# A change to a kernel

A Trainium2 kernel in raw Bass for eight cores. Each change is traced through the code before it is run; then its result is given, and at the end why.

## The inputs

From the reference program:

~~~python
kernel_name = 'mk_xattn_ffn_d2_seqx_r8_2c94a7'
~~~

The reference program's inputs, by name, type and shape, before any split over the cores:

~~~text
x: float32 [32, 128, 128]
ctx_1024: float32 [32, 128, 128]
L0_xattn_Wq: float32 [128, 128]
L0_xattn_bq: float32 [128]
L0_xattn_Wk: float32 [128, 128]
L0_xattn_bk: float32 [128]
L0_xattn_Wv: float32 [128, 128]
L0_xattn_bv: float32 [128]
L0_xattn_Wo: float32 [128, 128]
L0_xattn_bo: float32 [128]
L0_ffn_clip_x: float32 [1]
L0_ffn_clip_down: float32 [1]
L0_ffn_w_gate: float32 [352, 128]
L0_ffn_w_up: float32 [352, 128]
L0_ffn_w_down: float32 [128, 352]
L1_xattn_Wq: float32 [128, 128]
L1_xattn_Wk: float32 [128, 128]
L1_xattn_Wv: float32 [128, 128]
L1_xattn_bv: float32 [128]
L1_xattn_Wo: float32 [128, 128]
L1_xattn_bo: float32 [128]
L1_ffn_gate_w: float32 [16, 128]
L1_ffn_expert_bias: float32 [16]
L1_ffn_w1: float32 [16, 128, 128]
L1_ffn_w2: float32 [16, 128, 128]
L1_ffn_w3: float32 [16, 128, 128]
L1_ffn_sw1: float32 [128, 128]
L1_ffn_sw2: float32 [128, 128]
L1_ffn_sw3: float32 [128, 128]
~~~

## The kernel

This version passes the check below. Parts that the changes do not touch are left out, as marked.

~~~python
from contextlib import ExitStack, contextmanager
import concourse.bass as bass
from concourse import mybir
F32 = mybir.dt.float32
F16 = mybir.dt.float16
BF16 = mybir.dt.bfloat16
ALU = mybir.AluOpType
ACT = mybir.ActivationFunctionType
AX = mybir.AxisListType
P = 128
B = 32
S = 128
D = 128
H = 16
DK = D // H
HG = 4
NG = H // HG
CB = 4
CT = CB * S
# ... lines 20 to 22 left out
OB = B // CORES
# ... lines 24 to 27 left out
E = 16
TOPK = 4
R = HG * DK
# ... lines 31 to 39 left out
PACKED = P + 8 * D + 6 + HG
# ... lines 41 to 51 left out
def build(nc, x, ctxT, w, consts, outT):
    ds = bass.ds
    with ExitStack() as top:
        def sb(name, shape, dt=F32):
            return top.enter_context(nc.sbuf_tensor(name, shape, dt))
        def sem(name):
            return top.enter_context(nc.semaphore(name))
# ... lines 59 to 74 left out
        head_mask = columns[:, 6:6 + HG]
        packedb = sb("packedb", [P, P + 2 * HG * P], BF16)
        identb = packedb[:, 0:P]
        maskS, maskT = packedb[:, P:P + HG * P], packedb[:, P + HG * P:]
# ... lines 79 to 82 left out
        HL = sb("HL", [P, 2, 4, CT], F16)
        KD = sb("KD", [P, 2, HG, CT], F16)
        QDW = sb("QDW", [P, 2, NG * HG * CT // 2])
        QD = [QDW[:, u, :].bitcast(F16).rearrange("p (g h t) -> p g h t", g=NG, h=HG) for u in range(2)]
# ... lines 87 to 90 left out
        EXPERTS = E + 1
        n_w = EXPERTS * D
        w_hi, w_lo = (sb(f"experts_{part}", [P, 3 * n_w], F16) for part in ("hi", "lo"))
        SEL = sb("SEL", [2 * E, E, P], F16)
        GW = sb("GW", [P, E])
        EB = sb("EB", [P, E])
        sel_col = sb("sel_col", [2 * E, E])
        PS = top.enter_context(nc.psum_tensor("PS", [P, 8 * 512], F32))
        bank = [PS[:, n * 512:(n + 1) * 512] for n in range(8)]
        def chunk_root(dve, moments, b, step):
# ... lines 101 to 103 left out
            nc.vector.tensor_tensor(NWS[:, :], RSTD[:, :], RSTD[:, :], ALU.mult).then_inc(step, 1)
            dve.wait_ge(step, 3)
            nc.vector.tensor_tensor(NWS[:, :], NWS[:, :], VAR[:, :], ALU.mult).then_inc(step, 1)
            dve.wait_ge(step, 4)
            nc.vector.tensor_scalar(NWS[:, :], NWS[:, :], -0.5, 1.5, ALU.mult, ALU.add).then_inc(step, 1)
            dve.wait_ge(step, 5)
            nc.vector.tensor_tensor(RSTD[:, :], NWS[:, :], RSTD[:, :], ALU.mult).then_inc(step, 1)
# ... lines 111 to 114 left out
        q_hi, q_lo, k_hi, k_lo = range(4)
        RING_V = 3
        V_SLOT1 = NC % RING_V
        def k_stores(scratch, u):
            rows = scratch.rearrange("(m n d) t -> m d n t", n=3, d=DK)
            return [(rows[:, :, n, :], HL[:, u, part, :]) for n, part in ((0, k_hi), (2, k_hi), (1, k_lo))]
        def q_stores(scratch, u):
            rows = scratch.rearrange("(m n d) t -> m d n t", n=3, d=DK)
            return [(rows[:, :, n, :], HL[:, u, part, :]) for n, part in ((0, q_hi), (1, q_hi), (2, q_lo))]
        def k_loads(scratch, u):
            return [(KP[u][0:MROW, :, :], scratch.rearrange("(g r) t -> r g t", g=NG))]
        def q_loads(scratch, u):
            rows = scratch.rearrange("(g h r) t -> h r g t", g=NG, h=HG)
            step = MROW // HG
            return [(QD[u][step * h:step * (h + 1), :, h, :], rows[h]) for h in range(HG)]
        K_PIECE, V_PIECE, XT_PIECE, Q_PIECE = range(4)
# ... lines 131 to 133 left out
        def layer(L):
# ... lines 135 to 137 left out
            chunks = nb // CB
            TL = 3 if first else OB
            if first:
                PIECES = [(4 * c + p - (5 if c else 9), c, p) for c in range(chunks) for p in range(4)]
                PIECES += [(4 * chunks + p - 5, chunks, p) for p in (K_PIECE, V_PIECE)]
            else:
                PIECES = [(-2, 0, XT_PIECE), (-1, 0, Q_PIECE)]
            order = {(c, p): n for n, (_, c, p) in enumerate(PIECES)}
# ... lines 146 to 148 left out
            LOWS = [(c, p) for _, c, p in PIECES if p in (K_PIECE, Q_PIECE)]
            low_order = {cp: n for n, cp in enumerate(LOWS)}
# ... lines 151 to 154 left out
            LAST = nb + TL + 3
            def max_bank(b, half):
                if not first and (b, half) == (nb - 1, 1):
                    return 4
                return 2 * half if b < TL else 0
            def piece_bank(c, p):
                if first and (c, p) == (1, V_PIECE):
                    return bank[6]
                return bank[(0, 1, 6, 5)[p]] if first and c == 0 else bank[5]
            def q_slot(c):
                return c % 2
            def v_slot(c):
                return c % RING_V if first else V_SLOT1
            with ExitStack() as own:
                def osb(name, shape, dt=F32):
                    return own.enter_context(nc.sbuf_tensor(f"{name}{L}", shape, dt))
                XN = osb("XN", [P, 2, CB, D])
                XNT = osb("XNT", [P, 2, CT])
                PT = osb("PT", [P, 2, NG, HG * S])
                OT = osb("OT", [P, 2, 2 * S])
                M = osb("M", [P, 2, H])
                MT = osb("MT", [H, 2, S], F16)
                REC = osb("REC", [P, 2, H])
                OQ = osb("OQ", [P, 2, D])
                OF = osb("OF", [P, 2, S])
# ... lines 180 to 191 stand in the diff
                stored_q = [sem(f"q_stored{u}_{t}") for u in range(2)]
                prob_in = [sem(f"probs_operands_loaded{u}_{t}") for u in range(2)]
                s_mm, maxed = sem(f"scores_ready_{t}"), sem(f"maxima_taken_{t}")
                m_turned, m_kept = sem(f"maxima_turned_{t}"), sem(f"maxima_kept_{t}")
                m_in = [sem(f"maxima_row_loaded{u}_{t}") for u in range(2)]
                st_mm, exped = sem(f"scores_T_ready_{t}"), sem(f"probs_ready_{t}")
                pv, ot_kept, turned = sem(f"pv_done_{t}"), sem(f"out_T_kept_{t}"), sem(f"out_turned_{t}")
                recd, normed = sem(f"denominators_inverted_{t}"), sem(f"out_normalised_{t}")
                of_turned, of_kept = sem(f"out_F_turned_{t}"), sem(f"out_F_kept_{t}")
                proj, added = sem(f"out_projected_{t}"), sem(f"residual_added_{t}")
                otz = sem(f"out_bank_zeroed_{t}")
                root = sem(f"own_root_{t}")
                NPROB = (1 if first else 0) + HG
                def wait(eng, semaphore, value):
                    if value > 0:
                        eng.wait_ge(semaphore, value)
                def alive(b):
                    return 0 <= b < nb
                def late(s):
                    return not first and s == nb
                with nc.Block() as block:
                    @block.sync
                    def _(sp):
                        def load_ctx(c):
                            if c >= 2:
                                sp.wait_ge(piece_mm, order[c - 2, V_PIECE] + 1)
                            col = c % NC
                            sp.dma_start(CX[:, c % 2, :], ctxT[:, col * CT:(col + 1) * CT]).then_inc(cx_in[c % 2], 16)
                        def store(c, piece, stores, done):
                            sp.wait_ge(kept, order[c, piece] + 1)
                            for n, (dst, src) in enumerate(stores):
                                if n == len(stores) - 1:
                                    sp.wait_ge(low, low_order[c, piece] + 1)
                                sp.dma_start(dst, src).then_inc(done, 16)
                        def store_k(c):
                            store(c, K_PIECE, k_stores(k_scratch[c % 2], q_slot(c)), stored_k[c % 2])
                        def store_q(c):
                            store(c, Q_PIECE, q_stores(q_scratch[c % 2], q_slot(c)), stored_q[c % 2])
                        def load_k(c):
                            u = q_slot(c)
# ... lines 232 to 238 left out
                        def load_q(c):
                            u = q_slot(c)
# ... lines 241 to 247 left out
                        def store_maxima(b):
                            u, tok = q_slot(b // CB), slice(b % CB * S, (b % CB + 1) * S)
# ... lines 250 to 258 left out
                        for s in range(START, LAST):
                            for c in range(chunks + first):
# ... lines 261 to 264 left out
                                if first and c < chunks:
# ... lines 266 to 274 left out
                            if alive(s - 1):
# ... lines 276 to 279 left out
                        if first:
                            load_k(chunks)
                            u = q_slot(chunks)
                            sp.wait_ge(prob_in[u], 16 * (NPROB * (chunks // 2) + 1))
                    @block.gpsimd
                    def _(pool):
# ... lines 286 to 290 left out
                        def normalise(which, moments, aggregated, c, out, done):
# ... lines 292 to 294 left out
                            v, r = NWT[:, which, 0, :], NWT[:, which, 1, :]
                            pool.wait_ge(aggregated, (c + 1) * CB)
                            link(nc.gpsimd.tensor_tensor(v, var, CONST[:, 0, :], ALU.add))
                            link(nc.gpsimd.tensor_tensor(r, v, CONST[:, 1, :], ALU.pow))
                            link(nc.gpsimd.tensor_tensor(v, v, r, ALU.mult))
                            link(nc.gpsimd.tensor_tensor(v, v, r, ALU.mult))
                            link(nc.gpsimd.tensor_tensor(v, v, CONST[:, 1, :], ALU.mult))
                            link(nc.gpsimd.tensor_tensor(v, v, CONST[:, 2, :], ALU.add))
                            link(nc.gpsimd.tensor_tensor(r, r, v, ALU.mult))
                            link(nc.gpsimd.tensor_tensor(out, X[:, b, :], mean.unsqueeze(2).to_broadcast(full), ALU.subtract))
                            nc.gpsimd.tensor_tensor(out, out, r.unsqueeze(2).to_broadcast(full), ALU.mult).then_inc(done, 1)
                        def normalise_in(c):
                            if c >= 2:
                                pool.wait_ge(piece_mm, order[c - 2, XT_PIECE] + 1)
                            pool.wait_ge(xn0, c)
                            normalise(0, MV0, agg0, c, XN[:, c % 2], xn0)
                        def normalise_out(c):
                            normalise(1, MV1, agg1, c, XOWN[:, :, :] if c == 0 else X[:, c * CB:(c + 1) * CB, :], xn1)
                        def add_bias(c):
                            if first and c == 0:
                                pool.wait_ge(biases_made, 1)
                            pool.wait_ge(xn0, c + 1 if first else OB)
# ... lines 317 to 336 stand in the diff
                                if s == -3:
                                    nc.gpsimd.memset(QDW[:, 1, :], 0.0).then_inc(zeroed[1], 1)
                                for c in range(chunks):
                                    if c > 0 and s == 4 * c - 8:
                                        normalise_in(c)
                                    if s == 4 * c - 2:
# ... lines 343 to 357 stand in the diff
                            n = order[c, p]
                            u = q_slot(c)
                            out = piece_bank(c, p)
                            if not first or n >= 4 and (c, p) != (1, V_PIECE):
                                wait(pe, kept, n)
                                wait(pe, low, sum(order[cp] < n for cp in LOWS))
                            if first and (c, p) == (1, V_PIECE):
                                pe.wait_ge(kept, order[0, XT_PIECE] + 1)
                            if p == XT_PIECE:
                                for j in range(CB):
                                    pe.wait_ge(xn0, c + 1 if first else j + 1)
                                    ins = nc.tensor.transpose(out[:, j * S:(j + 1) * S], XN[:, u, j, :], identf)
                            weights = 1 if not first or c == chunks else 0
                            if p == K_PIECE:
                                pe.wait_ge(cx_in[u], 16 * (c // 2 + 1))
                                ins = nc.tensor.matmul(out[:, :], WK[:, weights, :], CX[:, u, :], start=True, stop=True)
                            if p == V_PIECE:
                                for j in range(CB):
                                    ins = nc.tensor.matmul(out[:, j * D:(j + 1) * D], CX[:, u, j * S:(j + 1) * S],
                                                           WV[:, weights, :], start=True, stop=True)
                            if p == Q_PIECE:
                                pe.wait_ge(kept, order[c, XT_PIECE] + 1)
                                ins = nc.tensor.matmul(out[:, :], WQ[:, weights, :], XNT[:, u, :], start=True, stop=True)
                            ins.then_inc(piece_mm, 1)
                        def scores(b, half):
                            c = b // CB
                            u, tok = q_slot(c), slice(b % CB * S, (b % CB + 1) * S)
                            at = max_bank(b, half)
                            if at < 4:
                                wait(pe, maxed, 2 * b + half - (1 if b < TL else 0))
                            else:
                                pe.wait_ge(kept, len(PIECES))
                                pe.wait_ge(low, len(LOWS))
                            for k in range(2):
                                if not first:
                                    nc.tensor.matmul(bank[at + k], identb, maskS, start=True, stop=False)
                            if half == 0 and b % CB == 0:
                                pe.wait_ge(kept, order[c, Q_PIECE] + 1)
                                if first:
                                    pe.wait_ge(spread, c + 1)
                            for k in range(2):
                                rows = slice(R * (2 * half + k), R * (2 * half + k + 1))
                                ins = nc.tensor.matmul(bank[at + k], HL[rows, u, q_hi, tok], KD[rows, u, :, tok],
                                                       start=first, stop=True, tile_position=(rows.start, 0))
                            ins.then_inc(s_mm, 1)
                        def scores_T(b, g):
                            c = b // CB
                            u, tok = q_slot(c), slice(b % CB * S, (b % CB + 1) * S)
                            if g == 0 and b == 0:
                                pe.wait_ge(maxed, 2 * TL if first else 2 * (nb - 1))
                            wait(pe, exped, b * NG + g - 1)
                            if not first:
                                nc.tensor.matmul(bank[2 + g % 2], identb, maskT, start=True, stop=False)
                            if g == 0:
                                if b % CB == 0:
                                    pe.wait_ge(prob_in[u], 16 * NPROB * (c // 2 + 1))
                                pe.wait_ge(m_in[b % 2], 16 * (b // 2 + 1))
                            nc.tensor.matmul(bank[2 + g % 2], KP[u][0:MROW + 1, g, tok], QD[u][0:MROW + 1, g, :, tok],
                                             start=first, stop=True).then_inc(st_mm, 1)
                        def turn_maxima(b):
                            pe.wait_ge(maxed, 2 * b + 2)
                            wait(pe, m_kept, b)
                            wait(pe, normed, b - TL)
                            if first and b == 0:
                                pe.wait_ge(kept, order[1, V_PIECE] + 1)
                            nc.tensor.transpose(bank[6][0:H, 0:S], M[:, b % 2, :], identf).then_inc(m_turned, 1)
                        def product_v(b):
# ... lines 425 to 427 left out
                            for half in range(2):
                                pe.wait_ge(exped, b * NG + 2 * half + 2)
                                for j in range(2):
                                    for c in range(HG):
                                        n = NP * half + 2 * c + j
                                        values = VR[:, v_slot(b // CB), b % CB].rearrange("p h v -> p (h v)")
                                        start = (n - j) * VS + j * VW
                                        ins = nc.tensor.matmul(bank[4][32 * c:32 * c + VS, half * S:(half + 1) * S],
                                                               values[:, start:start + VS],
                                                               PT[:, b % 2, n // HG, n % HG * S:(n % HG + 1) * S],
                                                               start=j == 0, stop=j == 1, tile_position=(0, 32 * c))
                                ins.then_inc(pv, 1)
                        def turn_out(b):
                            pe.wait_ge(ot_kept, b + 1)
                            wait(pe, m_kept, min(b + TL + 1, nb))
                            wait(pe, normed, b)
                            for half in range(2):
                                ins = nc.tensor.transpose(bank[6][:, half * S:(half + 1) * S],
                                                          OT[:, b % 2, half * S:(half + 1) * S], identf)
# ... lines 447 to 470 left out
                        for s in range(START, LAST):
                            t_, o = s - TL, s - TL - 1
                            if alive(s):
                                scores(s, 0)
                            if first and 0 <= s < TL:
                                warm(WARM_FILL)
                            if alive(t_):
                                scores_T(t_, 0)
                            if alive(o - 2):
                                project_out(o - 2)
                            if alive(t_):
                                scores_T(t_, 1)
                            if alive(s - 1) and not late(s):
                                turn_maxima(s - 1)
                            if alive(o):
                                product_v(o)
                            if alive(s):
                                scores(s, 1)
                            if alive(t_):
                                scores_T(t_, 2)
                            if first and 0 <= s < TL:
# ... lines 492 to 496 left out
                            if first and s == LAST - 1:
                                pe.wait_ge(maxed, 2 * nb)
                                pe.wait_ge(kept, len(PIECES))
                                pe.wait_ge(low, len(LOWS))
# ... lines 501 to 503 left out
                            if alive(t_):
                                scores_T(t_, 3)
                            if alive(o - 1):
                                turn_normed(o - 1)
                            if alive(o):
                                turn_out(o)
                    @block.scalar
                    def _(act):
                        def keep_piece(c, p):
                            u = q_slot(c)
                            weights = 1 if not first or c == chunks else 0
                            act.wait_ge(piece_mm, order[c, p] + 1)
# ... lines 516 to 518 left out
                            if p in (K_PIECE, Q_PIECE):
                                part, bias = (k_hi, 1) if p == K_PIECE else (q_hi, 0)
                                if first and c >= 2:
                                    if p == K_PIECE:
                                        act.wait_ge(stored_k[u], 48 * (c // 2))
                                        act.wait_ge(spread, c - 1)
                                    else:
                                        act.wait_ge(stored_q[u], 48 * (c // 2))
                                        act.wait_ge(s_mm, 2 * (c - 1) * CB)
                                ins = nc.scalar.activation(HL[:, u, part, :], src, ACT.Identity,
                                                           bias=bqk[:, weights, bias:bias + 1])
                            if p == V_PIECE:
# ... lines 531 to 534 left out
                                slot = V_SLOT1 if c == chunks else v_slot(c)
                                ins = nc.scalar.copy(VR[:, slot, :, :, 0:DK].rearrange("p b h d -> p (b h) d"),
                                                     src.rearrange("p (m d) -> p m d", d=DK))
                            ins.then_inc(kept, 1)
# ... lines 539 to 550 left out
                        def keep_out_F(b):
                            act.wait_ge(of_turned, b + 1)
                            wait(act, proj, b - 1)
                            nc.scalar.copy(OF[:, b % 2, :], bank[7][:, 0:S]).then_inc(of_kept, 1)
# ... lines 555 to 559 left out
                            act.wait_ge(const_made, 1)
                            nc.scalar.activation(SIG[:, 0:1], onesf[:, 0:1], ACT.Exp)
                        for s in range(START, LAST):
                            t_, o = s - TL, s - TL - 1
                            if first and s == -5:
                                nc.scalar.activation(QDW[:, 0, :], onesf[:, 0:1].to_broadcast([P, NG * HG * CT // 2]),
                                                     ACT.Copy, scale=0.0).then_inc(zeroed[0], 1)
                            if alive(t_):
                                probs(t_, 0)
                                probs(t_, 1)
                            if alive(s - 1) and not late(s):
                                keep_maxima(s - 1)
                            if alive(o):
                                keep_out_T(o)
                            if alive(t_):
                                probs(t_, 2)
                            if late(s):
                                keep_maxima(s - 1)
                            for c, p in at_step.get(s, []):
                                keep_piece(c, p)
                            if first and s == 2:
                                act.wait_ge(biases_mm, 1)
# ... lines 582 to 591 stand in the diff
                    def _(dve):
                        def stats_in(b):
                            if b % CB == 0:
                                dve.wait_ge(x_in[b // CB], 16)
                            nc.vector.bn_stats(STATS[:, 0, b, :], X[:, b, :]).then_inc(st0, 1)
                        def moments_in(b):
                            dve.wait_ge(st0, b + 1)
                            nc.vector.bn_aggr(MV0[:, b, :], STATS[:, 0, b, :]).then_inc(agg0, 1)
                        def make_low(c, p):
                            weights = 1 if not first or c == chunks else 0
                            u = q_slot(c)
                            part, bias = (k_hi, 1) if p == K_PIECE else (q_hi, 0)
# ... lines 604 to 618 stand in the diff
                            out = bank[6][:, 0:2 * S].rearrange("p (h v) -> p h v", v=HV)
                            nc.vector.reciprocal(REC[:, b % 2, :].unsqueeze(2), out[:, :, DK:DK + 1]).then_inc(recd, 1)
                            dve.wait_ge(recd, b + 1)
                            nc.vector.tensor_tensor(OQ[:, b % 2, :].rearrange("p (h d) -> p h d", d=DK), out[:, :, 0:DK],
                                                    REC[:, b % 2, :].unsqueeze(2).to_broadcast([P, H, DK]),
                                                    ALU.mult).then_inc(normed, 1)
                        def maxima(b, half):
                            if half == 0:
                                wait(dve, m_turned, b - 1)
                            dve.wait_ge(s_mm, 2 * b + half + 1)
                            at = 512 * max_bank(b, half)
                            nc.vector.tensor_reduce(M[:, b % 2, 2 * HG * half:2 * HG * (half + 1)],
                                                    PS[:, at:at + 1024].rearrange("p (h t) -> p h t", t=S),
                                                    AX.X, ALU.max).then_inc(maxed, 1)
                        def residual(b):
                            if b % CB == 0:
                                dve.wait_ge(biased, b // CB + 1)
                            dve.wait_ge(proj, b + 1)
                            nc.vector.tensor_tensor(X[:, b, :], bank[7][:, S:S + D], X[:, b, :], ALU.add).then_inc(added, 1)
                        def stats_out(b):
                            dve.wait_ge(added, b + 1)
                            nc.vector.bn_stats(STATS[:, 1, b, :], X[:, b, :]).then_inc(st1, 1)
# ... lines 641 to 649 left out
                        def normalise_own():
                            chunk_root(dve, MV0, 0, root)
                            for b in range(OB):
                                ins = nc.vector.tensor_scalar(XN[:, 0, b, :], X[:, b, :], MEAN[:, b:b + 1],
                                                              RSTD[:, b:b + 1], ALU.subtract, ALU.mult)
# ... lines 655 to 660 left out
                        for s in range(START, LAST):
                            o = s - TL - 1
                            if first and s == START + OB:
                                prepare_biases(dve)
                            if s == (START + OB if first else nb):
                                wait(dve, maxed, 0 if first else 2 * nb)
                                nc.vector.memset(bank[4][:, 0:2 * S], 0.0).then_inc(otz, 1)
                            if alive(o - 1):
                                normalise(o - 1)
                            if alive(s):
                                maxima(s, 0)
                            if alive(o - 2):
                                residual(o - 2)
                            for b in stats_step.get(s, []):
                                stats_in(b)
                            if alive(o - 2):
                                stats_out(o - 2)
                            if alive(s):
                                maxima(s, 1)
                            for b in stats_step.get(s, []):
                                moments_in(b)
                                if b == OB - 1:
                                    dve.wait_ge(agg0, OB)
# ... lines 684 to 692 stand in the diff
                            if first:
                                for weight_step in weight_steps[2 * max(s - WEIGHTS_FROM, 0):2 * max(s + 1 - WEIGHTS_FROM, 0)]:
                                    weight_step()
                                for c in range(chunks - 1):
                                    if s == 4 * c + CB + TL + 6:
                                        chunk_max(c)
                        if first:
                            for weight_step in weight_steps[2 * (LAST - WEIGHTS_FROM):]:
                                weight_step()
                            for c in range(chunks - 1):
                                if 4 * c + CB + TL + 6 >= LAST:
                                    chunk_max(c)
                            c = chunks - 1
                            dve.wait_ge(agg1, nb)
                            chunk_root(dve, MV1, c * CB, last_root)
                            dve.wait_ge(xn1, chunks - 1)
                            for b in range(c * CB, nb):
                                ins = nc.vector.tensor_scalar(X[:, b, :], X[:, b, :], MEAN[:, b - c * CB:b - c * CB + 1],
                                                              RSTD[:, b - c * CB:b - c * CB + 1], ALU.subtract, ALU.mult)
                            ins.then_inc(xn1, 1)
                            chunk_max(c)
        SIG = sb("SIG", [P, 2])
# ... lines 715 to 753 left out
        def prepare_biases(dve):
            dve.wait_ge(packed_in, 16 * len(packed_loads))
            for L in range(2):
                ins = nc.vector.tensor_scalar(BVW[:, L, :], identf, 0.0, bvc[:, L:L + 1], ALU.mult, ALU.add)
# ... lines 758 to 761 left out
        def prepare_biases(dve):
            dve.wait_ge(packed_in, 16 * len(packed_loads))
            for L in range(2):
                ins = nc.vector.tensor_scalar(BVW[:, L, :], identf, 0.0, bvc[:, L:L + 1], ALU.mult, ALU.add)
# ... lines 766 to 778 left out
        def ffn_weights_vector(dve):
# ... lines 780 to 791 left out
            def scales():
                linked()
                link(nc.vector.tensor_scalar(SW[:, :], SW[:, :], 1.0 / QMAX, None, ALU.mult))
# ... lines 795 to 797 left out
            def round_tiles(k):
                def stage():
                    linked()
                    for m in range(k * NI, (k + 1) * NI):
                        rows = WR[0:ROWS[m % NI], m, :]
                        ins = nc.vector.tensor_scalar(rows, rows, ISW[0:ROWS[m % NI], m:m + 1], MAGIC, ALU.mult, ALU.add)
                    link(ins)
                return stage
            def round_down():
                link(nc.vector.tensor_scalar(WDR[:, :], WDR[:, :], ISW[:, 2 * NI:], MAGIC, ALU.mult, ALU.add))
            def clip_tiles():
                linked()
                nc.vector.tensor_scalar(WR[:, :, :], WR[:, :, :], MAGIC, QMAX, ALU.subtract, ALU.min).then_inc(quantised, 1)
            def clip_down():
                nc.vector.tensor_scalar(WDR[:, :], WDR[:, :], MAGIC, QMAX, ALU.subtract, ALU.min).then_inc(quantised, 1)
            def diagonal():
                nc.vector.tensor_scalar(sd_diag[:, :], identf, SW[:, 2 * NI:], None, ALU.mult).then_inc(sd_made, 1)
            def select_columns():
                link(nc.vector.scalar_tensor_tensor(sel_col[:, :], identf[0:2 * E, E:2 * E], 1.0 / LOSCALE,
                                                    identf[0:2 * E, 0:E], ALU.mult, ALU.add))
            def select(part):
                def stage():
                    if part == 0:
                        linked()
                    e = slice(part * E // 2, (part + 1) * E // 2)
                    nc.vector.tensor_copy(SEL[:, e, :], sel_col[:, e].unsqueeze(2).to_broadcast([2 * E, E // 2, P]))
# ... lines 824 to 849 left out
        def ffn():
# ... lines 851 to 854 left out
            with ExitStack() as own:
                def osb(name, shape, dt=F32):
                    return own.enter_context(nc.sbuf_tensor(name, shape, dt))
                QX = osb("QX", [P, 2, CB, D])
                XQ = osb("XQ", [P, 2, CT], BF16)
                SL = osb("SL", [P, RING, CT])
                UL = osb("UL", [P, 2, CT])
                HS = osb("HS", [P, 2, NI, CT])
                HQ = osb("HQ", [P, NI, CT], BF16)
                YB = osb("YB", [P, OB, D])
                CM = osb("CM", [P, NI, NC])
                CMS, RS = osb("CMS", [P, NI]), osb("RS", [P, NI])
# ... lines 867 to 896 left out
                with nc.Block() as block:
                    @block.vector
                    def _(dve):
# ... lines 900 to 908 left out
                        def activation_scale(which, done):
                            link(nc.vector.tensor_scalar(SACT[:, which:which + 1], amax_bank[:, P:P + 1], SIG[:, which:which + 1],
                                                         1.0 / QMAX, ALU.mult, ALU.mult))
                            link(nc.vector.reciprocal(INV[:, which:which + 1], SACT[:, which:which + 1]))
                        def product(n, i):
# ... lines 914 to 916 left out
                            nc.vector.tensor_tensor(hidden_of(n)[:, i, :], up_bank[m % RING], SL[:, m % RING, :],
                                                    ALU.mult).then_inc(hid, 1)
# ... lines 919 to 932 left out
                        nc.vector.tensor_scalar(SWX[:, :], SW[:, 0:2 * NI], SACT[:, 0:1], None, ALU.mult).then_inc(x_scale, 1)
# ... lines 934 to 945 left out
                        link(nc.vector.tensor_tensor(CMS[:, :], CMS[:, :], SWX[:, NI:], ALU.mult))
# ... lines 947 to 950 left out
                        link(nc.vector.tensor_scalar(RS[:, :], SWX[:, NI:], INV[:, 1:2], None, ALU.mult))
# ... lines 952 to 954 left out
                        link(nc.vector.tensor_scalar(last, last, RS[0:rows, LAST_TILE:], MAGIC, ALU.mult, ALU.add))
                        link(nc.vector.tensor_scalar(last, last, MAGIC + QMAX, MAGIC - QMAX - 1.0, ALU.min, ALU.max))
                        nc.vector.tensor_scalar(HQ[0:rows, LAST_TILE, :], last, MAGIC, None, ALU.subtract).then_inc(h_last, 1)
# ... lines 958 to 963 left out
                        link(nc.vector.scalar_tensor_tensor(YB[:, :, :], out, SACT[:, 1:2],
                                                            SDB[:, :].unsqueeze(1).to_broadcast([P, OB, D]),
                                                            ALU.mult, ALU.mult))
# ... lines 967 to 974 left out
                    def _(pool):
# ... lines 976 to 980 left out
                        def product(n):
# ... lines 982 to 986 left out
                            nc.gpsimd.tensor_tensor(hidden_of(n)[0:rows, LAST_TILE, :], UL[0:rows, n % 2, :],
                                                    SL[0:rows, m % RING, :], ALU.mult).then_inc(hid_last, 1)
# ... lines 989 to 1074 left out
        W1, W3, W2 = ([part[:, n * n_w:(n + 1) * n_w].rearrange("p (e i) -> p e i", i=D) for part in (w_hi, w_lo)]
                      for n in range(3))
        def moe():
            TOK = OB * S
            EN = E + 1
            SHARED = E
            order = [SHARED] + list(range(E))
            AHEAD = 3
            RING = AHEAD + 2
            SLOTS = 4
            POOL_LOWS = EN - 2
            with ExitStack() as own:
                def osb(name, shape, dt=F32):
                    return own.enter_context(nc.sbuf_tensor(name, shape, dt))
                XN = osb("XNR", [P, OB, D])
                XT = osb("XTR", [P, TOK])
                XH, XL = osb("XHR", [P, TOK], F16), osb("XLR", [P, TOK], F16)
                T8 = osb("T8", [P, OB, 8])
                RAW, ABOVE, EQ, SC = (osb(n, [P, OB, E]) for n in ("RAW", "ABOVE", "EQ", "SC"))
                BI, CUT = osb("BI", [P, OB, E + TOPK]), osb("CUT", [P, OB, E + TOPK])
                CNT = osb("CNT", [P, OB])
                GH = osb("GH", [P, OB, E], F16)
                GP = osb("GP", [P, OB, 2 * E])
                GT = osb("GT", [2 * E, TOK], F16)
                SL = osb("SLE", [P, 2, TOK])
                HU = osb("HU", [P, RING, TOK])
                HE = osb("HE", [P, SLOTS, TOK])
                HH, HL = (osb(n, [P, SLOTS, TOK], F16) for n in ("HH", "HLE"))
                YT = osb("YT", [P, TOK])
# ... lines 1104 to 1106 left out
                gate_mm, up_mm, spread, down = sem("e_gate_mm"), sem("e_up_mm"), sem("gates_spread"), sem("e_down_mm")
# ... lines 1108 to 1111 left out
                full = [P, OB, E]
# ... lines 1113 to 1118 left out
                def make_low(engine, j):
                    return engine.tensor_tensor(HL[:, j % SLOTS, :], HE[:, j % SLOTS, :], HH[:, j % SLOTS, :], ALU.subtract)
                with nc.Block() as block:
                    @block.tensor
                    def _(pe):
                        def split_product(out, weights, e, hi, lo, first, last):
                            nc.tensor.matmul(out, weights[0][:, e, :], hi, start=first, stop=False, skip_group_check=True)
                            nc.tensor.matmul(out, weights[0][:, e, :], lo, start=False, stop=False, skip_group_check=True)
                            return nc.tensor.matmul(out, weights[1][:, e, :], hi, start=False, stop=last,
                                                    skip_group_check=True)
                        def gate_up(j):
                            k, e = j % 2, order[j]
# ... lines 1131 to 1136 left out
                        def spread_gates(j):
                            e = order[j]
# ... lines 1139 to 1144 left out
                            nc.tensor.matmul(gbanks[j % 2][:, :], SEL[:, e, :], GT[:, :],
                                             start=True, stop=True).then_inc(spread, 1)
                        def down_mm(j):
                            k = j % SLOTS
                            low_made(pe, j)
                            ins = split_product(ybank[:, :], W2, order[j], HH[:, k, :], HL[:, k, :], j == 0, j == EN - 1)
# ... lines 1151 to 1161 left out
                        for b in range(OB):
                            ins = nc.tensor.matmul(gbanks[0][:, b * E:(b + 1) * E], XT[:, b * S:(b + 1) * S], GW[:, :],
# ... lines 1164 to 1169 left out
                        for b in range(OB):
                            ins = nc.tensor.transpose(rbank[0:2 * E, b * S:(b + 1) * S], GP[:, b, :], identf)
# ... lines 1172 to 1184 left out
                    def _(act):
# ... lines 1186 to 1207 left out
                        nc.scalar.copy(GT[:, :], rbank[0:2 * E, :]).then_inc(g_kept, 1)
# ... lines 1209 to 1226 left out
                    def _(dve):
# ... lines 1228 to 1232 left out
                        def make_product(j):
# ... lines 1234 to 1237 left out
                            nc.vector.tensor_tensor(HU[:, j % RING, :], bank[2 + j % 2][:, :], SL[:, j % 2, :],
                                                    ALU.mult).then_inc(product, 1)
                        def gate(j):
# ... lines 1241 to 1243 left out
                            if order[j] == SHARED:
                                ins = nc.vector.tensor_copy(HE[:, j % SLOTS, :], HU[:, j % RING, :])
                            else:
                                dve.wait_ge(spread, j)
                                ins = nc.vector.tensor_tensor(HE[:, j % SLOTS, :], HU[:, j % RING, :],
                                                              gbanks[j % 2][:, :], ALU.mult)
                            ins.then_inc(hid, 1)
                        nc.vector.memset(BI[:, :, E:], -BIG)
                        chunk_root(dve, MV1, 0, root)
                        for b in range(OB):
                            nc.vector.tensor_scalar(XN[:, b, :], X[:, b, :], MEAN[:, b:b + 1], RSTD[:, b:b + 1],
                                                    ALU.subtract, ALU.mult).then_inc(xn, 1)
                        dve.wait_ge(x_hi, 1)
                        nc.vector.tensor_tensor(XL[:, :], rbank[:, :], XH[:, :], ALU.subtract).then_inc(x_lo, 1)
                        dve.wait_ge(logits, 1)
                        nc.vector.tensor_copy(RAW[:, :, :], gbanks[0][:, 0:OB * E])
                        link(nc.vector.tensor_tensor(BI[:, :, 0:E], gbanks[0][:, 0:OB * E].rearrange("p (b e) -> p b e", b=OB),
                                                     EB[:, :].unsqueeze(1).to_broadcast(full), ALU.add))
                        for b in range(OB):
                            ins = nc.vector.max(T8[:, b, :], BI[:, b, 0:E])
# ... lines 1264 to 1268 left out
                        link(nc.vector.tensor_tensor(ABOVE[:, :, :], CUT[:, :, 0:E], BI[:, :, 0:E], ALU.is_equal))
                        link(nc.vector.scalar_tensor_tensor(SC[:, :, :], ABOVE[:, :, :], -BIG, RAW[:, :, :],
                                                            ALU.mult, ALU.add))
                        link(nc.vector.tensor_reduce(CNT[:, :], SC[:, :, :], AX.X, ALU.max))
                        nc.vector.tensor_tensor(SC[:, :, :], SC[:, :, :], CNT[:, :].unsqueeze(2).to_broadcast(full),
                                                ALU.subtract).then_inc(ex, 1)
# ... lines 1275 to 1278 left out
                        link(nc.vector.tensor_tensor(EQ[:, :, :], EQ[:, :, :], CNT[:, :].unsqueeze(2).to_broadcast(full),
                                                     ALU.mult))
                        link(nc.vector.tensor_copy(GH[:, :, :], EQ[:, :, :]))
                        nc.vector.tensor_copy(GP[:, :, 0:E], GH[:, :, :])
                        link(nc.vector.tensor_tensor(GP[:, :, E:], EQ[:, :, :], GH[:, :, :], ALU.subtract))
                        nc.vector.tensor_scalar(GP[:, :, E:], GP[:, :, E:], LOSCALE, None, ALU.mult).then_inc(gates, 1)
# ... lines 1285 to 1300 left out
def kernel(**inputs):
# ... lines 1302 to 1314 left out
    place = np.arange(P)[:, None] // DK % HG
    columns += [(place == np.arange(HG)[None]).astype(np.float32)]
    shared = {
        "packed": np.concatenate(columns, 1),
        "packedb": np.concatenate([np.eye(P)] + [neg] * HG + [neg.T] * HG, 1).astype(ml_dtypes.bfloat16),
# ... lines 1320 to 1344 left out
~~~

## The check

Each version is built for the chip and then run in the instruction-level simulator with its race detector on. The run must end, and the outputs must be finite and agree with the reference within bounds. A version can fail by a data race, a semaphore race, a deadlock, NaN or inf, wrong values, a read of memory that it has not written, or a refusal by the build. The simulator fills memory that was never written with NaN and refuses most reads of bytes that still belong to an earlier tile.

## Change 1, to the kernel above

~~~diff
--- before.py
+++ after.py
@@ -180,12 +180,13 @@
                 if first:
                     CX = osb("CX", [P, 2, CT])
                     NWT = osb("NWT", [P, 2, 2, CB])
-                    w_raw = osb("w_raw", [P, n_w])
-                    w_in, w_split = sem("expert_weights_loaded"), sem("expert_weights_split")
                     cx_in = [sem(f"ctx_loaded{u}") for u in range(2)]
                     st0, agg0, xn1, pstep = sem("stats_in"), sem("moments_in"), sem("x_out_normed"), sem("norm_step")
                     spread, last_root = sem("k_spread"), sem("last_root")
                     stored_k = [sem(f"k_stored{u}") for u in range(2)]
+                else:
+                    w_raw = osb("w_raw", [P, 2, n_w])
+                    w_in, w_split = [sem(f"expert_weights_loaded{n}") for n in range(3)], sem("expert_weights_split")
                 st1, agg1 = sem(f"stats_out_{t}"), sem(f"moments_out_{t}")
                 xn0, biased = sem(f"x_normed_{t}"), sem(f"x_biased_{t}")
                 piece_mm, kept, low = (sem(f"{n}_{t}") for n in ("piece_mm", "piece_kept", "low_made"))
@@ -317,20 +318,30 @@
                             xs = X[:, c * CB:(c + 1) * CB, :]
                             nc.gpsimd.tensor_tensor(xs, xs, BO[:, L, :].unsqueeze(1).to_broadcast([P, CB, D]),
                                                     ALU.add).then_inc(biased, 1)
+                        def spread_k(c):
+                            u = q_slot(c)
+                            pool.wait_ge(spread, c)
+                            pool.wait_ge(kept, order[c, K_PIECE] + 1)
+                            if c >= 2:
+                                pool.wait_ge(s_mm, 2 * (c - 1) * CB)
+                            for h in range(HG):
+                                ins = nc.gpsimd.tensor_scalar(KD[:, u, h, :], HL[:, u, k_hi, :], head_mask[:, h:h + 1],
+                                                              None, ALU.mult)
+                            ins.then_inc(spread, 1)
                         def split_weights(n):
                             a, b = (("w1", "sw1"), ("w3", "sw3"), ("w2", "sw2"))[n]
                             hi, lo = (part[:, n * n_w:(n + 1) * n_w] for part in (w_hi, w_lo))
-                            pool.wait_ge(w_in, 32 * (n + 1))
-                            nc.gpsimd.tensor_copy(hi, w_raw[:, :]).then_inc(w_split, 1)
+                            pool.wait_ge(w_in[n], 32)
+                            nc.gpsimd.tensor_copy(hi, w_raw[:, n % 2, :]).then_inc(w_split, 1)
                             pool.wait_ge(w_split, 2 * n + 1)
-                            nc.gpsimd.tensor_tensor(lo, w_raw[:, :], hi, ALU.subtract).then_inc(w_split, 1)
+                            nc.gpsimd.tensor_tensor(lo, w_raw[:, n % 2, :], hi, ALU.subtract).then_inc(w_split, 1)
                         def load_weights(n):
                             a, b = (("w1", "sw1"), ("w3", "sw3"), ("w2", "sw2"))[n]
-                            if n:
-                                pool.wait_ge(w_split, 2 * n)
-                            raw = w_raw[:, :].rearrange("p (e i) -> p e i", i=D)
-                            pool.dma_start(raw[:, 0:E, :], w[a]).then_inc(w_in, 16)
-                            pool.dma_start(raw[:, E, :], w[b]).then_inc(w_in, 16)
+                            if n >= 2:
+                                pool.wait_ge(w_split, 2 * (n - 1))
+                            raw = w_raw[:, n % 2, :].rearrange("p (e i) -> p e i", i=D)
+                            pool.dma_start(raw[:, 0:E, :], w[a]).then_inc(w_in[n], 16)
+                            pool.dma_start(raw[:, E, :], w[b]).then_inc(w_in[n], 16)
                         if first:
                             prepare_pool(pool, root)
                             for s in range(START, LAST + 3):
@@ -343,15 +354,19 @@
                                         add_bias(c)
                                     if c < chunks - 1 and s == 4 * c + CB + TL + 3:
                                         normalise_out(c)
-                                for n in range(3):
-                                    if s == 4 + 8 * n:
-                                        load_weights(n)
-                                    if s == 7 + 8 * n:
-                                        split_weights(n)
+                                for c in range(1, chunks + 1):
+                                    if s == (4 * c - 4 if c > 1 else TL):
+                                        spread_k(c)
                             own_power(pool, last_root)
                         else:
+                            load_weights(0)
+                            load_weights(1)
                             own_power(pool, root)
                             add_bias(0)
+                            split_weights(0)
+                            load_weights(2)
+                            split_weights(1)
+                            split_weights(2)
                     @block.tensor
                     def _(pe):
                         def piece(c, p):
@@ -582,10 +597,10 @@
                                 nc.scalar.copy(BO[:, :, :], bank[7][:, 0:2 * D]).then_inc(biases_made, 1)
                                 act.wait_ge(clips_in, 16 * len(clip_loads))
                                 nc.scalar.activation(SIG[:, :], clips[:, :], ACT.Exp, scale=-1.0).then_inc(expd, 1)
+                            if alive(o - 1):
+                                keep_out_F(o - 1)
                             if alive(t_):
                                 probs(t_, 3)
-                            if alive(o - 1):
-                                keep_out_F(o - 1)
                         if first:
                             ffn_weights_act(act)
                     @block.vector
@@ -604,15 +619,6 @@
                             dve.wait_ge(kept, order[c, p] + 1)
                             nc.vector.scalar_tensor_tensor(HL[:, u, part + 1, :], piece_bank(c, p), bqk[:, weights, bias:bias + 1],
                                                            HL[:, u, part, :], ALU.add, ALU.subtract).then_inc(low, 1)
-                        def spread_k(c):
-                            u = q_slot(c)
-                            dve.wait_ge(kept, order[c, K_PIECE] + 1)
-                            if c >= 2:
-                                dve.wait_ge(s_mm, 2 * (c - 1) * CB)
-                            for h in range(HG):
-                                ins = nc.vector.tensor_scalar(KD[:, u, h, :], HL[:, u, k_hi, :], head_mask[:, h:h + 1],
-                                                              None, ALU.mult)
-                            ins.then_inc(spread, 1)
                         def normalise(b):
                             dve.wait_ge(turned, b + 1)
                             wait(dve, of_turned, b - 1)
@@ -684,9 +690,6 @@
                                     normalise_own()
                             if alive(o - 2):
                                 moments_out(o - 2)
-                            for c in range(chunks + 1 if first else 0):
-                                if s == (4 * c - 4 if c > 1 else (-8, TL)[c]):
-                                    spread_k(c)
                             for c, p in at_step.get(s, []):
                                 if (c, p) in low_order:
                                     make_low(c, p)
~~~

### Trace

1. The diff, hunk by hunk.
   - Hunk 1: in layer 0, `w_raw` `[P, n_w]` and its two semaphores go. In layer 1, `w_raw` `[P, 2, n_w]`, a list of three `w_in` and `w_split` arrive.
   - Hunk 2: a `spread_k` appears on gpsimd, writing `KD` and incrementing `spread`. `split_weights` and `load_weights` use slot `n % 2` and `w_in[n]`.
   - Hunk 3: the layer 0 pool loop drops the weight steps and calls `spread_k(c)` for `c in range(1, chunks + 1)`. Layer 1 gets three loads and three splits.
   - Hunk 4: `keep_out_F(o - 1)` moves ahead of `probs(t_, 3)` on the scalar engine (`OF`, bank 7).
   - Hunk 5: the vector `spread_k` definition is removed.
   - Hunk 6: its calling loop is removed.

2. Hunk 1, names and space. `n_w = 17 * 128 = 2176`, so the old `w_raw` takes 8704 bytes per partition and the new one 17408. It moves out of layer 0 and into layer 1, which lacks `CX` (4096 bytes) and the old `w_raw` (8704). Against layer 0's earlier own tensors the net difference is about 4.5 KiB, less `NWT`. The top-level total is left out, so no sum can be formed. `w_in` and `w_split` are used only by the two helper functions, whose printed calls now sit in the `else` arm where the names exist.

3. Hunk 2, weight buffers. Does a load overwrite a slot still being read? The sequence is loads 0 and 1 into slots 0 and 1, then `split_weights(0)` taking `w_split` to 1 and then 2. `load_weights(2)` has `if n >= 2: pool.wait_ge(w_split, 2 * (n - 1))`, so it waits for 2, when both reads of slot 0 are complete. `split_weights(1)` waits `w_in[1]` at 32 and takes `w_split` to 4; `split_weights(2)` waits `w_in[2]` at 32 and ends at 6.

4. Could the loads in flight share a completion count? The Trainium skill's DMA page says that two transfers on one semaphore can fill each other's count. Each `w_in[n]` receives two DMAs, and the wait is for the full 32, which only both completions reach. Separate semaphores for n = 0, 1, 2 keep the overlapped loads apart, so that suspicion is answered by `pool.wait_ge(w_in[n], 32)`.

5. Hunk 2, operands of the gpsimd `spread_k`. It reads `HL[:, u, k_hi, :]` (F16, SBUF) and the `[P, 1]` float32 column `head_mask[:, h:h + 1]`, and writes `KD[:, u, h, :]` (F16, SBUF). No PSUM is touched, so the ban on GpSimd accessing PSUM is respected. Before each product there are waits on `kept` for the K piece and, for c at least 2, on `s_mm`.

6. Hunks 3, 5 and 6: the trips of `spread_k` before and after. Before, the vector loop ran `for c in range(chunks + 1 if first else 0)` with `s == (4 * c - 4 if c > 1 else (-8, TL)[c])`. That gives c = 0 at s = -8, c = 1 at s = TL = 3, c = 2 at s = 4, and so on to c = 8 at s = 28 (B = 32, CB = 4, so chunks = 8). Nine increments of `spread` result.

7. After, the pool loop runs `for c in range(1, chunks + 1)` with `s == (4 * c - 4 if c > 1 else TL)`. That gives c = 1 at 3, c = 2 at 4, up to c = 8 at 28: eight calls. Chunk 0 is not among them. Question: does another printed line spread chunk 0? The vector definition is gone, and so is the loop that called it at s = -8. The gpsimd definition is called only from the new loop.

8. Could a left-out line supply it? Left-out lines are the same in both versions, and in the old version they stood beside the vector call for c = 0. Every printed wait counts exactly one increment per chunk: `pe.wait_ge(spread, c + 1)` in `scores`, and `act.wait_ge(spread, c - 1)` before `HL` is reused for chunk c, meaning chunk c - 2 is spread. An extra hidden increment would put all these one too early. Was the s = -8 call really emitted? The K piece of chunk 0 is scheduled at `4 * 0 + 0 - 9 = -9`, so for that piece the range must begin by -9 and includes -8. The old call therefore carried the first increment.

9. Follow the pool queue. At s = 3 it reaches `spread_k(1)`, whose first line is `pool.wait_ge(spread, c)`, that is, spread at least 1. The only increments of `spread` left are the ends of `spread_k(1)` to `spread_k(8)` on this same queue, all behind this wait. The count stays 0 and the pool stops there.

10. Follow the tensor queue. At s = 0, `scores(0, 0)` has half 0 and `b % CB == 0`, so after the Q piece it executes `pe.wait_ge(spread, c + 1)`, spread at least 1. That also cannot be met. `KD[:, 0]` has no writer for chunk 0, but no matmul reads it, because the wait stands ahead of the read. So the unwritten bytes do not become the failure.

11. The stop spreads. `s_mm` stays 0, so the vector engine waits in `maxima(0, 0)` at `dve.wait_ge(s_mm, 1)`, and the scalar engine cannot receive `scores_T` results. No cross-engine path leads back to an increment of `spread`, and no scheduling order changes this.

12. Hunk 4, in brief. Does the scalar queue now wait in a new cycle? `keep_out_F(o - 1)` waits `of_turned` at o. On the tensor queue the printed order is `scores_T(t_, 3)` and then `turn_normed(o - 1)`, whose body is left out. `scores_T(t_, 3)` waits for `exped` at `b * NG + 2`, which the earlier `probs` calls supply, so it does not need `probs(t_, 3)`. `wait(act, proj, b - 1)` with b = o - 1 asks for proj o - 2, and `project_out(o - 2)` precedes it on the tensor queue. No second cycle is seen here.

13. Removed waits. The vector block's waits on `kept` and `s_mm` travel with `spread_k` to the pool, and the added `pool.wait_ge(spread, c)` puts the increments in sequence. That last wait presupposes a count of 1 left by chunk 0, which is exactly what went missing.

14. Weighing. The weight double buffer, the operands and the reordered copy show no fault in the printed lines. The missing chunk 0 spread is met on every schedule: the tensor engine stops at its first score and the pool at `spread_k(1)`. The forecast is a deadlock, with both engines waiting for a first increment of `spread` that only instructions behind the pool's wait could give.

Verdict before the run: it deadlocks (chance of passing: 3 in 100).

### Result

The version deadlocked.

~~~text
DeadlockException: Deadlock detected!
simulate(): machine quiescent with 56 timeline(s) still parked — deadlock:
  core 0 I-2479: parked on SemWait { wait: SyncWait { sync_type: semaphore, id: 140, ant_name: Some("piece_mm_L0"), wait_mode: sem_ge_imm, wait_value: Some(5), wait_reg: None }, receive_overhead_ns: 8 }
  core 0 I-3307: parked on SemWait { wait: SyncWait { sync_type: semaphore, id: 147, ant_name: Some("scores_ready_L0"), wait_mode: sem_ge_imm, wait_value: Some(1), wait_reg: None }, receive_overhead_ns: 7 }
[cut]
~~~

## Trying a fix

Steps 7, 9 and 10 found it: the pool loop omits chunk 0, so `pool.wait_ge(spread, c)` and the first score wait forever. `scores_ready_L0` at 1 is the vector engine in `maxima(0, 0)`; `piece_mm_L0` at 5 is likely `keep_piece(1, K_PIECE)`. The message is cut.

~~~diff
--- before.py
+++ after.py
@@ -321,5 +321,5 @@
                         def spread_k(c):
                             u = q_slot(c)
-                            pool.wait_ge(spread, c)
+                            wait(pool, spread, c)
                             pool.wait_ge(kept, order[c, K_PIECE] + 1)
                             if c >= 2:
@@ -355,6 +355,6 @@
                                     if c < chunks - 1 and s == 4 * c + CB + TL + 3:
                                         normalise_out(c)
-                                for c in range(1, chunks + 1):
-                                    if s == (4 * c - 4 if c > 1 else TL):
+                                for c in range(chunks + 1):
+                                    if s == (4 * c - 4 if c > 1 else (-8, TL)[c]):
                                         spread_k(c)
                             own_power(pool, last_root)
~~~

The pool now spreads chunk 0 at step -8, once `kept` reaches 1, which needs nothing from `spread`. Nine increments result again, all on one queue, and every printed count fits. The new risk is a left-out line of the pool's preparation that holds it, or an unordered load of `head_mask`. The larger `w_raw` in layer 1 and the moved `keep_out_F` were hidden behind the stop, but their printed waits agree. A pass is expected. Chance of passing: 89 in 100.

The patched version failed with a data race.

~~~text
PsumBankConflict: PSUM bank conflict (core 0): PE WRITE(PS) and the earlier DVE READ(PS) both use PSUM bank 0, partitions 0-31, and nothing orders them: the earlier instruction is DVE instruction #24 and engine PE is only synchronized with DVE instructions through #23. Two engines may not access one 2048-byte PSUM bank within the same 32-partition quadrant at the same time, reads included and whether or not their bytes overlap (here partitions 0-127 on DVE and 0-127 on PE): the bank is one single-ported RAM per partition and the hardware does not arbitrate. On trn2 the NEFF runs to completion and NRT reports TRAINIUM_NC_ERROR_TYPE_PSUM_COLLISION (NRT_EXEC_COMPLETED_WITH_ERR, code 1004), a colliding read can return corrupted data and a colliding Activation or DVE write is mostly dropped; measured for every pairing of a PE write, an Activation read or write and a DVE read or write in one block, clean across quadrants and across banks. Order the two with a semaphore wait, or put them on different banks. (neuron-cc's scheduler fences such pairs, in a pass concourse does not run; Tile ser
~~~

### A second try, on top of the first

The first fault is gone, but the first patch fell short and opened this race. The tensor engine's write to `PS` bank 0 is likely the first score, `scores(0, 0)`, since `max_bank` gives 0. The vector engine's instruction #24, a read of bank 0, is likely `make_low(0, K_PIECE)`, since `piece_bank` gives `bank[0]` there. That score waits for `kept` and `spread`, not for `low`. Before change 1 the vector engine itself counted chunk 0 in `spread`, likely after that read, so the wait covered both. A count from gpsimd, which waits only for `kept`, says nothing of the read, and the order reached ends at #23. A repair must give back that order or put the two on different banks. A wait on `low` would also do, but putting chunk 0 back on the vector queue restores every order it carried, and `spread_k(1)` already waits for it. The message is cut.

~~~diff
--- before.py
+++ after.py
@@ -355,6 +355,6 @@
                                     if c < chunks - 1 and s == 4 * c + CB + TL + 3:
                                         normalise_out(c)
-                                for c in range(chunks + 1):
-                                    if s == (4 * c - 4 if c > 1 else (-8, TL)[c]):
+                                for c in range(1, chunks + 1):
+                                    if s == (4 * c - 4 if c > 1 else TL):
                                         spread_k(c)
                             own_power(pool, last_root)
@@ -691,4 +691,10 @@
                             if alive(o - 2):
                                 moments_out(o - 2)
+                            if first and s == -8:
+                                dve.wait_ge(kept, order[0, K_PIECE] + 1)
+                                for h in range(HG):
+                                    ins = nc.vector.tensor_scalar(KD[:, 0, h, :], HL[:, 0, k_hi, :], head_mask[:, h:h + 1],
+                                                                  None, ALU.mult)
+                                ins.then_inc(spread, 1)
                             for c, p in at_step.get(s, []):
                                 if (c, p) in low_order:
~~~

The vector engine's count for chunk 0 stands where it stood in the passing kernel, so the first score is ordered after the read of bank 0. Chunks 1 to 8 stay on gpsimd, whose wait for `spread` at 1 keeps the counts in order, and nine result. The remaining risk is another order that the later vector spreads carried, or a fault in layer 1's weight buffers. The later scores have their own waits on `maxed`, so a pass is likely. Chance of passing: 90 in 100.

The patched version passed the check.

The run confirms that a vector count for chunk 0 ends both the deadlock and the race in the simulator; the patched version was not run on a chip. It does not prove which read #24 is; that and its place before the spread rest on left-out lines. Try 1 has `pool.wait_ge(spread, c)` "wait forever", but the pool likely stops earlier, in `add_bias(0)`. The patch cures both faults and gives up only chunk 0's move to gpsimd.

## Why change 1 failed

A wait whose only increments stand behind waits for the same missing count cannot end. This follows from the code. The vector call at `s == -8` gave the first count before the change. The Trainium skill's hang guide lists unsatisfiable semaphore waits as a cause, so a chip would hang too (not run).

The second fault has another rule: a semaphore orders only what its incrementing engine had finished or waited for. The vector queue's own count carried its earlier reads of PSUM along; a gpsimd count behind `kept` does not. The Trainium skill's PSUM page says that two engines on one bank and quadrant at once raise a hardware error, and that a colliding read can return wrong data. A chip is therefore exposed to that as well wherever the score and the read overlap in time.

The trace in hindsight. The forecast was right. Steps 7, 8 and 10 decided it: eight calls instead of nine, and no first increment.

Step 9 is likely false in "The pool stops there". `add_bias(0)` stands earlier, at s = 4*0 - 2 = -2, and waits for `biases_made`, which the scalar engine raises at s = 2, after the piece it is likely parked on. The pool therefore likely never reaches `spread_k(1)`; step 14 repeats this. `spread` stays 0 either way.

Step 11's "the scalar engine cannot receive `scores_T` results" holds, but that is likely not where the engine stops: the message fits an earlier scalar wait, for `piece_mm` 5. Its `maxima(0, 0)` claim fits the message.

Step 13 follows the waits that moved with `spread_k`, but not the order that the vector queue itself gave to the tensor engine through `spread`. The first try met that gap as a race on bank 0.

Step 6's chunks = 8 and step 8's start of the range rest on left-out lines. The patched version keeps the reordered copy of step 12 and passes in the simulator, so no new cycle came of it.

To carry over. When a per-chunk producer moves to another engine, list the chunk indices called before and after, and find the instruction that gives the semaphore its first count. A loop that now starts at 1 behind a wait for 1 needs a separate producer for chunk 0. Then ask which earlier accesses of the old engine that count also ordered; a count from the new engine covers them only if that engine has itself waited, directly or through another engine, for a count that comes after them.
